# Vision transformer layer: patch embedding, grouped attention, quantised gated feed-forward

A Trainium2 kernel in raw Bass, and a series of changes to it. Each change is traced through the code, then its result is given.

The kernel embeds image patches, normalises them, runs attention with four key/value heads, adds the residual, and then runs a quantised gated feed-forward over groups of 512 tokens. In the attention phase the tensor, scalar, vector and Pool engines each run the same step sequence through `over_images`: unrolled lead-in steps, a hardware loop over pairs of images, and unrolled lead-out steps. One step works on several images at once, from `x + 3` for the input split down to `x + -1` for the output projection, and the sync engine issues the loads, transposes and stores in its own unrolled loop. Buffers such as `xt`, `x_parts` and `h1` alternate by image parity, and two `shared` PSUM banks serve the six `JOBS` in turn, with `take_bank` making the tensor engine wait until the previous user of the bank has been read. Ordering between engines comes from counting semaphores, whose thresholds in the attention phase are mostly computed from the image number.

## The inputs

The reference program's inputs, by name, type and shape:

~~~text
x: float32 [32, 3, 224, 224]
L0_tok_W: float32 [256, 588]
L0_tok_b: float32 [256]
L0_attn_wq: float32 [256, 256]
L0_attn_wk: float32 [256, 64]
L0_attn_wv: float32 [256, 64]
L0_attn_wo: float32 [256, 256]
L0_ffn_clip_x: float32 [1]
L0_ffn_clip_down: float32 [1]
L0_ffn_w_gate: float32 [704, 256]
L0_ffn_w_up: float32 [704, 256]
L0_ffn_w_down: float32 [256, 704]
~~~

## The kernel

This version passes the check below. Parts that the changes do not touch are left out, as marked.

~~~python
from contextlib import ExitStack
import numpy as np
import concourse.bass as bass
from concourse import mybir
F32 = mybir.dt.float32
BF16 = mybir.dt.bfloat16
FP16 = mybir.dt.float16
INT8 = mybir.dt.int8
ALU = mybir.AluOpType
ACT = mybir.ActivationFunctionType
AX = mybir.AxisListType
P = 128
IMAGES, CHANNELS, PATCH, GRID = 32, 3, 14, 16
TOKENS = GRID * GRID
TB = TOKENS // P
D = 256
DC = D // P
K_PATCH = CHANNELS * PATCH * PATCH
KC = -(-(K_PATCH + 1) // P)
K_LAST = K_PATCH + 1 - (KC - 1) * P
HEADS, KV, HD = 16, 4, 16
GROUPS = HEADS // KV
QK = HEADS + KV
QKV_COLS = (HEADS + 2 * KV) * HD
I = 704
IM = -(-I // P)
IH = I - (IM - 1) * P
EPS = 1e-5
QMAX = 127.0
PARTS = ((0, 0), (0, 1), (1, 0))
ROUND = 1.5 * 2.0 ** 23
MASKED = -1e30
FAR = 60000.0
W_UNIT = 64.0
M_UNIT = 64.0
SCALE = HD ** -0.5
PAIRS_U = 6
PAIRS_S = HEADS // 2
UNIT_TILES = [(0, 0), (1, 0), (1, 1)]
GT = 512
NG = IMAGES * TOKENS // GT
GTT = GT // P
A_HALVES = ((0, 3 * GT), (3 * GT, (IM - 1) * GT + GT // 2))
A_COLS = (IM - 1) * GT + GT // 2
POOL_M = (1, 4)
DVE_M = (0, 2, 3, 5)
class Image:
    def __init__(self, pair, offset):
        self.pair, self.offset = pair, offset
        self.known = isinstance(pair, int)
        self.n = 2 * pair + offset
        self.parity = offset % 2
        self.half = pair + offset // 2
    def __add__(self, k):
        return Image(self.pair, self.offset + k)
    def exists(self):
        return not self.known or 0 <= self.n < IMAGES
FIRST_LOOPED, LOOPED_PAIRS = 4, (IMAGES - 8) // 2
LEAD_IN = [Image(0, n) for n in range(-2, FIRST_LOOPED)]
LEAD_OUT = [Image(0, n) for n in range(FIRST_LOOPED + 2 * LOOPED_PAIRS, IMAGES + 1)]
def over_images(eng, step):
    for x in LEAD_IN:
        step(x)
    with eng.Fori(0, LOOPED_PAIRS) as i:
        step(Image(i, FIRST_LOOPED))
        step(Image(i, FIRST_LOOPED + 1))
    for x in LEAD_OUT:
        step(x)
def wait(eng, sem, value):
    if isinstance(value, int) and value <= 0:
        return
    eng.wait_ge(sem, value)
JOBS = [("patch", 0), ("o_t", 0), ("o_t", 1), ("qkv", 0), ("qkv", 1), ("out", 0)]
PLACE = {"patch": 2, "qkv": 2, "o_t": -1, "out": -1}
PER_IMAGE = {"patch": 1, "qkv": 2, "o_t": 2, "out": 1}
def vit_layer(nc, x_t, w_emb, w_qkv, w_o, w_gate, w_up, w_down, clips, rope, eye, tri, out):
    with ExitStack() as ctx:
        def sem(name):
            return ctx.enter_context(nc.semaphore(name))
        def sb(name, shape, dt):
            return ctx.enter_context(nc.sbuf_tensor(name, shape, dt))
        act_all = sb("act_all", [P, NG * A_COLS], F32)
        wg_t = sb("wg_t", [P, DC, I], BF16)[:, :, :]
        wu_t = sb("wu_t", [P, DC, I], BF16)[:, :, :]
        wd_t = sb("wd_t", [P, IM, D], BF16)
        w_scale = sb("w_scale", [P, 2 * IM + DC], F32)
# ... lines 87 to 94 left out
        H_AT = NG * A_COLS - IMAGES * TB * D
        h_all = act_all[:, H_AT:NG * A_COLS]
        at = [0]
        def part(cols, dt=F32, rows=P):
            words = cols if dt == F32 else cols // 2
            view = act_all[0:rows, at[0]:at[0] + words]
            at[0] += words
            assert at[0] <= H_AT
            return view if dt == F32 else view.bitcast(dt)
# ... lines 104 to 168 left out
        pair = [ctx.enter_context(nc.psum_tensor(f"pair{k}", [P, 1024], F32)) for k in range(4)]
# ... lines 170 to 177 left out
        waits_passed = sem("waits_passed")
        consts_ready = sem("consts_ready")
        prep = sem("prep")
        weights_quantised = sem("weights_quantised")
        weights_turned = sem("weights_turned")
        weights_ready = sem("weights_ready")
        xt_loaded = [sem("xt_loaded0"), sem("xt_loaded1")]
        weights_high = sem("weights_high")
        weights_split = sem("weights_split")
        x_high_ready = sem("x_high_ready")
        x_low_ready = sem("x_low_ready")
        on_high_ready = sem("on_high_ready")
        done = {k: sem(f"{k}_done") for k in PLACE}
        read = {k: sem(f"{k}_read") for k in PLACE}
        max_turned = [sem("max_turned0"), sem("max_turned1")]
        first_turned = [sem("first_turned0"), sem("first_turned1")]
        second_turned = [sem("second_turned0"), sem("second_turned1")]
        on_low_ready = sem("on_low_ready")
        on_turned = [sem("on_turned0"), sem("on_turned1")]
        stats_done = sem("stats_done")
        var_ready = sem("var_ready")
        rstd_ready = sem("rstd_ready")
        h_high_ready = sem("h_high_ready")
        h_low_ready = sem("h_low_ready")
        h_turned = [sem("h_turned0"), sem("h_turned1")]
        centre_done = sem("centre_done")
# ... lines 204 to 252 left out
        CONSTS, FFN_WEIGHTS = 16 * 6, 16 * 7
        out_rows = out.rearrange("b (t p) e -> p b t e", p=P)
        out_grp = out.rearrange("(g a) (t p) e -> p g (a t) e", p=P, a=2)
        def fence(eng):
            eng.sem_inc(waits_passed, 1)
        def h_of(img, tb=None):
            if tb is None:
                return h_all[:, bass.ds(img.n * (TB * D), TB * D)]
            return h_all[:, bass.ds(img.n * (TB * D) + tb * D, D)]
        block = ctx.enter_context(nc.Block())
        @block.sync
        def _(sp):
            def load_x(par, n):
                sp.dma_start(xt[par], x_t[n]).then_inc(xt_loaded[par], 16)
# ... lines 267 to 275 left out
            for natural, w in ((gate_n, w_gate), (up_n, w_up)):
# ... lines 277 to 279 left out
                for half in range(2):
                    sp.dma_start(natural[IH * half:IH * (half + 1), IM - 1, :],
                                 w[full:I, :]).then_inc(ffn_loaded, 16)
            def store_h1(n, k):
                sp.wait_ge(read["out"], n + 1)
                sp.dma_start(out_rows[:, bass.ds(n, 1)] if not isinstance(n, int) else out_rows[:, n:n + 1],
                             h1[k].rearrange("p (a t) e -> p a t e", a=1)).then_inc(h1_stored[k], 16)
            sp.dma_start(down_n, w_down.rearrange("(c p) i -> p c i", p=P)).then_inc(ffn_loaded, 16)
            def next_x(n):
                sp.wait_ge(x_high_ready, n - 1)
                sp.wait_ge(x_low_ready, n - 1)
                load_x(n % 2, n)
            def turn_h(n):
                sp.wait_ge(h_low_ready, n + 1)
                if n > 0:
                    sp.wait_ge(done["qkv"], n * 2)
                sp.dma_start_transpose(h_t.rearrange("p s b c t -> p (s b c) t"),
                                       h_parts.rearrange("p s e -> p (s e)")).then_inc(h_turned[n % 2], 16)
            def turn_max(n):
                sp.wait_ge(high_ready, n + 1)
                if n > 0:
                    sp.wait_ge(unit_scored, n * PAIRS_U)
                sp.dma_start_transpose(max_op.rearrange("p b g t -> p (b g) t"),
                                       max_stack.rearrange("p b h k -> p (b h k)")).then_inc(max_turned[n % 2], 16)
            def turn_stack(n):
                sp.wait_ge(stack_copied, n + 1)
                sp.wait_ge(low_ready, n + 1)
                sp.wait_ge(max_ready, n + 1)
                if n >= 2:
                    sp.wait_ge(scored, (n - 1) * PAIRS_S)
                for first, last, turned in ((4, 10, first_turned), (0, 4, second_turned)):
                    for tb in range(TB):
                        sp.dma_start_transpose(
                            qk_op[n % 2][:, first:last, tb * P:(tb + 1) * P],
                            stacks[n % 2][:, tb, 2 * first:2 * last, :].rearrange("p h k -> p (h k)")
                        ).then_inc(turned[n % 2], 16)
            def turn_on(n):
                sp.wait_ge(on_low_ready, n + 1)
                if n > 0:
                    sp.wait_ge(done["out"], n)
                sp.dma_start_transpose(on_t.rearrange("p s b c t -> p (s b c) t"),
                                       on_parts.rearrange("p s e -> p (s e)")).then_inc(on_turned[n % 2], 16)
            def step(x):
                v, z, y, w = (x + 5).exists(), (x + 2).exists(), (x + 1).exists(), (x + -1).exists()
                if z:
                    turn_h(x.n + 2)
                if w:
                    turn_on(x.n - 1)
                if v:
                    next_x(x.n + 5)
                if w:
                    store_h1(x.n - 1, (x.n - 1) % 2)
                if y:
                    turn_stack(x.n + 1)
                if z:
                    turn_max(x.n + 2)
            next_x(2)
            for n in range(-2, IMAGES + 1):
                step(Image(0, n))
            for k in range(2):
                sp.wait_ge(h1_stored[k], 8 * IMAGES)
            def turn_x(g, k):
                if g == 0:
                    sp.wait_ge(xq_first_ready, 1)
                else:
                    sp.wait_ge(xq_ready, g)
                if g >= 2:
                    sp.wait_ge(up_done, (g - 1) * IM)
                sp.dma_start_transpose(xq_t[k].rearrange("p b c t -> p (b c) t"),
                                       xq[k].rearrange("p t e -> p (t e)")).then_inc(xq_turned[k], 16)
            for g in range(NG):
                turn_x(g, g % 2)
            for k in range(2):
                sp.wait_ge(xq_turned[k], 8 * NG)
            sp.wait_ge(act_ready, len(DVE_M) * NG)
            sp.wait_ge(act_by_pool, len(POOL_M) * NG)
            def load_g(g, slot):
                sp.dma_start(h_in[slot], out_grp[:, g]).then_inc(g_loaded[slot], 16)
            def store_g(turn, slot, load=True):
                g = 4 * turn + slot
                sp.wait_ge(y_ready, g + 1)
                sp.dma_start(out_grp[:, g], h_in[slot]).then_inc(y_stored[slot], 16)
                if load:
                    other = (slot + 2) % 4
                    sp.wait_ge(y_stored[other], 16 * (turn if slot < 2 else turn + 1))
                    load_g(g + 2, other)
            for g in range(4):
                load_g(g, g)
            for g in range(4):
                store_g(0, g, load=(g >= 2))
            with sp.Fori(1, NG // 4 - 1) as i:
                for slot in range(4):
                    store_g(i, slot)
            for slot in range(4):
                store_g(NG // 4 - 1, slot, load=(slot < 2))
            for slot in range(4):
                sp.wait_ge(y_stored[slot], 16 * (NG // 4))
        @block.tensor
        def _(pe):
            def take_bank(img, job):
                at = JOBS.index(job)
                x, back = img + -PLACE[job[0]], 2
                while back < 4 * len(JOBS):
                    turn, place = divmod(at - back, len(JOBS))
                    kind, nth = JOBS[place]
                    last = x + (PLACE[kind] + turn)
                    if last.exists():
                        wait(pe, read[kind], last.n * PER_IMAGE[kind] + (nth + 1))
                        break
                    back += 2
                return shared[at % 2]
            def patch(x, tb):
                z = x + 2
                b = shared[JOBS.index(("patch", 0)) % 2][:, tb * D:(tb + 1) * D]
                if tb == 0:
                    take_bank(z, ("patch", 0))
                if x.known and z.n == 0 and tb == 0:
                    pe.wait_ge(weights_split, 1)
                if tb == 0:
                    pe.wait_ge(x_high_ready, z.n + 1)
                    pe.wait_ge(x_low_ready, z.n + 1)
                xs = x_parts[z.parity]
                for c in range(KC):
                    k = P if c < KC - 1 else K_LAST
                    for sx, sw in PARTS:
                        mm = pe.matmul(b, xs[0:k, sx, c, tb * P:(tb + 1) * P], we[0:k, sw, c, :],
                                       start=(c == 0 and (sx, sw) == PARTS[0]),
                                       stop=(c == KC - 1 and (sx, sw) == PARTS[-1]))
                if tb == TB - 1:
                    mm.then_inc(done["patch"], 1)
            def project(x, tb):
                z = x + 2
                b = take_bank(z, ("qkv", tb))
                pe.wait_ge(h_turned[z.parity], z.half * 16 + 16)
                if x.known and z.n == 0 and tb == 0:
                    pe.wait_ge(weights_split, 3)
                for c in range(DC):
                    for sx, sw in PARTS:
                        mm = pe.matmul(b[:, 0:QKV_COLS], h_t[:, sx, tb, c, :], wqkv[:, sw, c, :],
                                       start=(c == 0 and (sx, sw) == PARTS[0]),
                                       stop=(c == DC - 1 and (sx, sw) == PARTS[-1]))
                mm.then_inc(done["qkv"], 1)
            def unit_pair(x, p):
                y = x + 1
                qt, kt = UNIT_TILES[p // 2]
                if x.known and y.n == 0 and p == 0:
                    pe.wait_ge(weights_ready, 2)
                if p == 0:
                    pe.wait_ge(max_turned[y.parity], y.half * 16 + 16)
                wait(pe, unit_reduced, y.n * PAIRS_U + p)
                for g in range(GROUPS):
                    for j in range(2):
                        kv = 2 * (p % 2) + j
                        rows = slice(32 * kv, 32 * kv + 32)
                        mm = pe.matmul(max_bank[j][:, g * P:(g + 1) * P], max_op[rows, qt, g, :],
                                       max_op[rows, kt, 4, :], start=True, stop=(qt != kt), skip_group_check=True)
                if qt == kt:
                    halves = (slice(0, 64), slice(64, 128)) if p % 2 == 0 else (slice(64, 128), slice(0, 64))
# ... lines 438 to 443 left out
            def score_pair(x, i):
# ... lines 445 to 453 left out
                for rows, b in zip(halves, st_bank):
                    mm = pe.matmul(b[:, TOKENS:3 * P], op[rows, k, P:TOKENS], op[rows, pair_, P:TOKENS],
                                   start=True, stop=True)
                mm.then_inc(scored, 1)
            def attend(x, half):
# ... lines 459 to 464 left out
                p = probs[half].rearrange("p (g h) k s -> p g h k s", g=2)
                for kv in range(KV):
                    pe.matmul(b[32 * kv:32 * kv + 32, :].rearrange("p (g t) -> p g t", g=2), v[:, 0, kv, :],
                              p[:, :, kv, 0:2, :].rearrange("p g k s -> p g (k s)"), start=True, stop=False,
                              skip_group_check=True)
                for kv in range(KV):
                    mm = pe.matmul(b[32 * kv:32 * kv + 32, :].rearrange("p (g t) -> p g t", g=2)[:, :, P:TOKENS],
                                   v[:, 1, kv, :], p[:, :, kv, 2, :], start=False, stop=True,
                                   skip_group_check=True)
                mm.then_inc(pv_done, 1)
            def o_turn(x, tb):
                w = x + -1
                b = take_bank(w, ("o_t", tb))
                if tb == 0:
                    pe.wait_ge(o_copied, w.n * 2 + 2)
                for g in range(GROUPS):
                    mm = pe.transpose(b[:, g * P:(g + 1) * P], o_sb[:, g, tb * P:(tb + 1) * P], eye_f)
                mm.then_inc(done["o_t"], 1)
            def out_project(x):
                w = x + -1
                b = take_bank(w, ("out", 0))
                pe.wait_ge(on_turned[w.parity], w.half * 16 + 16)
                for tb in range(TB):
                    for c in range(DC):
                        for sx, sw in PARTS:
                            mm = pe.matmul(b[:, tb * D:(tb + 1) * D], on_t[:, sx, tb, c, :],
                                           wo[:, sw, c, :], start=(c == 0 and (sx, sw) == PARTS[0]),
                                           stop=(c == DC - 1 and (sx, sw) == PARTS[-1]))
                mm.then_inc(done["out"], 1)
            def turn_weights(k):
                pe.wait_ge(weights_quantised, k + 1)
                if k < 2:
                    for c in range(DC):
# ... lines 498 to 518 left out
            def centre_weights():
                pe.wait_ge(consts_ready, 1)
                for c in range(DC):
                    mm = pe.matmul(bank[2][:, 0:QKV_COLS], ones, raw_wqkv[:, c, :], start=(c == 0),
                                   stop=(c == DC - 1))
                mm.then_inc(centre_done, 1)
            centre_weights()
            def step(x):
                z, y, w = (x + 2).exists(), (x + 1).exists(), (x + -1).exists()
                X = x.exists()
                if z:
                    patch(x, 0)
                if w:
                    attend(x + -1, 1)
                if z:
                    patch(x, 1)
                if X:
                    score_pair(x, 0)
                if y:
                    unit_pair(x, 0)
                if X:
                    score_pair(x, 1)
                if w:
                    o_turn(x, 0)
                if w:
                    o_turn(x, 1)
                if X:
                    score_pair(x, 2)
                if y:
                    unit_pair(x, 1)
                if X:
                    score_pair(x, 3)
                if y:
                    unit_pair(x, 2)
                if z:
                    project(x, 0)
                if X:
                    score_pair(x, 4)
                if y:
                    unit_pair(x, 3)
                if z:
                    project(x, 1)
                if X:
                    attend(x, 0)
                    score_pair(x, 5)
                if y:
                    unit_pair(x, 4)
                if X:
                    score_pair(x, 6)
                if w:
                    out_project(x)
                if y:
                    unit_pair(x, 5)
                if X:
                    score_pair(x, 7)
                if x.known and x.n == -2:
                    turn_weights(0)
                    turn_weights(1)
                    turn_weights(2)
            over_images(pe, step)
            def spread_peak(col):
                pe.matmul(bank[1][:, 0:P], small[:, col:col + 1].to_broadcast([P, P]), eye_k[:, :],
                          start=True, stop=True, skip_group_check=True).then_inc(peak_spread, 1)
            pe.wait_ge(scales, 1)
            spread_peak(4)
            def gate_up(half, k):
# ... lines 585 to 587 left out
                for m in range(IM):
                    slot = m % 3
                    for b, w, signal in ((bank[2 + slot], wg_t, gate_done), (bank[5 + slot], wu_t, up_done)):
                        if signal is gate_done:
                            wait(pe, silu_ready, g * IM + (m - 2))
                        elif m in POOL_M:
                            wait(pe, up_copied, g * len(POOL_M) + POOL_M.index(m))
                        else:
                            wait(pe, act_ready, g * len(DVE_M) + (DVE_M.index(m) - 1))
                        if m < IM - 1:
                            for c in range(DC):
# ... lines 599 to 610 left out
            with pe.Fori(1, NG // 2) as i:
                gate_up(i, 0)
                gate_up(i, 1)
            pe.wait_ge(act_ready, len(DVE_M) * NG)
            pe.wait_ge(up_copied, len(POOL_M) * NG)
            pe.wait_ge(silu_ready, IM * NG)
            pe.wait_ge(act_peak, 1)
            spread_peak(8)
            def down(g, k):
                if not isinstance(g, int) or g >= 2:
                    pe.wait_ge(down_scaled, g - 1)
                for m in range(IM):
                    if m % 3 == 0:
                        pe.wait_ge(aq_ready, g * 2 + (m // 3 + 1))
                    for t in range(GTT):
# ... lines 626 to 629 left out
                        else:
                            rows, o = slice(IH * (t // 2), IH * (t // 2) + IH), m * GT + (t % 2) * P
                            lhs, rhs = aq[k][rows, o:o + P], wd_t[rows, m, :]
                        mm = pe.matmul(b, lhs, rhs, start=(m == 0 and t % 2 == 0), stop=(m == IM - 1),
                                       skip_group_check=True)
                mm.then_inc(down_done, 1)
            down(0, 0)
# ... lines 637 to 641 left out
        def _(act):
            def embedded(x):
                z = x + 2
                act.wait_ge(done["patch"], z.n + 1)
                fence(act)
                act.activation(h_of(z), shared[JOBS.index(("patch", 0)) % 2][:, :],
                               ACT.Copy, scale=1.0 / W_UNIT).then_inc(read["patch"], 1)
                wait(act, h_turned[z.parity - 1], (z + -1).half * 16 + 16)
                act.wait_ge(read["patch"], z.n + 1)
                fence(act)
                act.activation(h_parts[:, 0], h_of(z), ACT.Copy).then_inc(h_high_ready, 1)
            def x_high(x):
                v = x + 3
                act.wait_ge(xt_loaded[v.parity], v.half * 16 + 16)
                wait(act, done["patch"], v.n - 1)
                act.activation(x_parts[v.parity][:, 0], xt[v.parity], ACT.Copy).then_inc(x_high_ready, 1)
            def projected(x, tb):
                z = x + 2
                act.wait_ge(done["qkv"], z.n * 2 + (tb + 1))
                if tb == 0:
                    act.wait_ge(rstd_ready, z.n + 1)
                    wait(act, rot_a_ready, z.n)
                    wait(act, rot_b_ready, z.n)
                    wait(act, v_ready, z.n)
                act.activation(qkv[:, tb, :], shared[JOBS.index(("qkv", tb)) % 2][:, 0:QKV_COLS],
                               ACT.Copy, scale=rstd[:, tb:tb + 1]).then_inc(read["qkv"], 1)
            def values(x):
                y = x + 1
                act.wait_ge(read["qkv"], y.n * 2 + 2)
                wait(act, pv_done, y.n * 2 - 2)
                act.activation(v_aug[y.parity][:, :, :, 0:HD],
                               qkv[:, :, QK * HD:QKV_COLS].rearrange("p b (h d) -> p b h d", h=KV),
                               ACT.Copy).then_inc(v_ready, 1)
            def high(x):
# ... lines 676 to 681 left out
            def exp_pair(x, i):
# ... lines 683 to 686 left out
                act.activation(probs[i // 4][:, o:o + 2, 0:3, :].rearrange("p h k s -> p h (k s)"),
                               pair[1][:, :].rearrange("p (h c) -> p h c", h=2)[:, :, 0:3 * P],
                               ACT.Exp, scale=SCALE).then_inc(exp_done, 1)
            def o_copy(img, b):
                act.wait_ge(pv_done, img.n * 2 + (b + 1))
                if b == 0:
                    wait(act, done["o_t"], img.n * 2)
                act.activation(o_sb[:, 2 - 2 * b:4 - 2 * b, :].rearrange("p g t -> p (g t)"), o_bank[b][:, :],
                               ACT.Copy).then_inc(o_copied, 1)
            def on_high(x):
                w = x + -1
                act.wait_ge(read["o_t"], w.n * 2 + 2)
                wait(act, on_turned[w.parity - 1], (w + -1).half * 16 + 16)
                act.activation(on_parts[:, 0], on.rearrange("p b e -> p (b e)"), ACT.Copy).then_inc(on_high_ready, 1)
            def weights_turned_copy():
                for k, t in enumerate((wg_t, wu_t)):
                    act.wait_ge(weights_turned, k + 1)
                    for c in range(DC):
                        op = act.activation(t[:, c, :], bank[2 + 2 * k + c][:, 0:I // 2].bitcast(BF16), ACT.Copy)
                op.then_inc(weights_ready, 1)
# ... lines 707 to 716 left out
            def step(x):
                v, z, y, w = (x + 3).exists(), (x + 2).exists(), (x + 1).exists(), (x + -1).exists()
                X = x.exists()
                if w:
                    o_copy(x + -1, 1)
                if z:
                    embedded(x)
                if X:
                    exp_pair(x, 0)
                    exp_pair(x, 1)
                if y:
                    values(x)
                if X:
                    exp_pair(x, 2)
                if v:
                    x_high(x)
                if X:
                    exp_pair(x, 3)
                if w:
                    on_high(x)
                if X:
                    exp_pair(x, 4)
                if z:
                    projected(x, 0)
                    projected(x, 1)
                if X:
                    exp_pair(x, 5)
                    o_copy(x, 0)
                    exp_pair(x, 6)
                    exp_pair(x, 7)
                if z:
                    high(x)
                if x.known and x.n == -2:
                    weights_turned_copy()
            over_images(act, step)
            act.activation(small[:, 14:15], small[:, 0:1], ACT.Silu)
            def widen_first():
                act.wait_ge(x_first_quantised, 1)
                act.activation(xq[0].rearrange("p t e -> p (t e)"), x8[0], ACT.Copy).then_inc(xq_first_ready, 1)
            def copy_up(g, m):
                j = POOL_M.index(m)
                act.wait_ge(up_done, g * IM + (m + 1))
                wait(act, act_by_pool, g * len(POOL_M) + (j - 1))
                act.activation(up_sb[j], bank[5 + m % 3][:, :], ACT.Copy, scale=gate_scale[:, IM + m:IM + m + 1]
                               ).then_inc(up_copied, 1)
            def pass_b(half, k):
                g = 2 * half + k
                for m in range(IM):
                    cols = GT if m < IM - 1 else GT // 2
                    act.wait_ge(gate_done, g * IM + (m + 1))
                    if m in POOL_M:
                        wait(act, act_by_pool, g * len(POOL_M) + POOL_M.index(m))
                    else:
                        wait(act, act_ready, g * len(DVE_M) + (DVE_M.index(m) - 1))
                    act.activation(silu[m % 3][:, 0:cols], bank[2 + m % 3][:, 0:cols], ACT.Silu,
                                   scale=gate_scale[:, m:m + 1]).then_inc(silu_ready, 1)
# ... lines 773 to 796 left out
        def _(pool):
            def mask(x, r):
                pool.wait_ge(exp_done, x.n * PAIRS_S + (r + 1))
                fence(pool)
                p = diagonals[r // 4][:, 4 * (r % 4):4 * (r % 4) + 4, :]
                pool.affine_select(out=p, in_=p, pattern=[[0, 4], [1, P]], compare_op=ALU.is_ge,
                                   fill=0.0, base=0, channel_multiplier=-1).then_inc(masked, 1)
            def rotate(x):
                z = x + 2
                pool.wait_ge(read["qkv"], z.n * 2 + 2)
                wait(pool, qk_ready, z.n)
                pool.tensor_tensor(rot_a, qk_of_qkv, rope_s[:, 0].to_broadcast([P, TB, QK, HD]),
                                   ALU.mult).then_inc(rot_a_ready, 1)
            def rotate_cross(x):
                z = x + 2
                pool.wait_ge(read["qkv"], z.n * 2 + 2)
                wait(pool, qk_ready, z.n)
                for half in range(2):
# ... lines 815 to 817 left out
                                            rope_s[:, 1, :, :, to].to_broadcast([P, TB, QK, 8]), ALU.mult)
                op.then_inc(rot_b_ready, 1)
            def flat(t):
                return t.rearrange("p b h d -> p (b h d)")
            def add_rotated(x):
                z = x + 2
                wait(pool, high_ready, z.n)
                wait(pool, low_ready, z.n)
                pool.wait_ge(rot_b_ready, z.n + 1)
                pool.wait_ge(rot_a_ready, z.n + 1)
                pool.tensor_tensor(flat(qk), flat(rot_a), flat(rot_b), ALU.add).then_inc(qk_ready, 1)
            def x_low(v):
                pool.wait_ge(x_high_ready, v.n + 1)
                pool.tensor_tensor(x_parts[v.parity][:, 1], xt[v.parity], x_parts[v.parity][:, 0],
                                   ALU.subtract).then_inc(x_low_ready, 1)
            def power(ready, n, to, of, signal, rows=None):
                pool.wait_ge(ready, n + 1)
                if rows is not None:
                    wait(pool, rows, n * 2)
                pool.tensor_tensor(to, of, neg_half, ALU.pow).then_inc(signal, 1)
            pool.wait_ge(consts_ready, 1)
            def step(x):
                v, z, w = (x + 3).exists(), (x + 2).exists(), (x + -1).exists()
                X = x.exists()
                if z:
                    power(var_ready, (x + 2).n, rstd, var, rstd_ready, read["qkv"])
                if X:
                    mask(x, 0)
                    mask(x, 1)
                    mask(x, 2)
                    mask(x, 3)
                if v:
                    x_low(x + 3)
                if X:
                    mask(x, 4)
                if z:
                    rotate_cross(x)
                if X:
                    mask(x, 5)
                if z:
                    rotate(x)
                if X:
                    mask(x, 6)
                if z:
                    add_rotated(x)
                if X:
                    mask(x, 7)
                if w:
                    power(var2_ready, (x + -1).n, rstd2s, var2, rstd2_ready)
# ... lines 867 to 882 left out
            def multiply(g, m):
                j = POOL_M.index(m)
                pool.wait_ge(up_copied, g * len(POOL_M) + (j + 1))
                pool.wait_ge(silu_ready, g * IM + (m + 1))
                o = g * A_COLS + m * GT
                pool.tensor_tensor(act_all[:, o:o + GT], up_sb[j], silu[m % 3], ALU.mult).then_inc(act_by_pool, 1)
# ... lines 889 to 891 left out
            for k in range(2):
                pool.wait_ge(h1_stored[k], 8 * IMAGES)
            for g in range(NG):
                if g + 2 < NG:
# ... lines 896 to 901 left out
        def _(dve):
            steps = [0]
            def link(op):
                steps[0] += 1
                op.then_inc(prep, 1)
                dve.wait_ge(prep, steps[0])
            def weights_low(nth, parts, raw_):
                dve.wait_ge(weights_high, nth)
                flat_ = "p c e -> p (c e)"
                dve.scalar_tensor_tensor(parts[:, 1].rearrange(flat_), raw_.rearrange(flat_), W_UNIT,
                                         parts[:, 0].rearrange(flat_), ALU.mult, ALU.subtract).then_inc(
                                             weights_split, 1)
# ... lines 914 to 948 left out
            FFN = ((gate_n, gate_q, IM), (up_n, up_q, IM), (down_n, down_q, DC))
# ... lines 950 to 987 left out
                    for tb in range(TB):
                        n_ = heads.stop - heads.start
                        op = dve.tensor_copy(
                            stack[:, tb, heads, first:first + 32].rearrange("p h (a d) -> p h a d", a=2),
                            max_stack[:, tb, heads, 0:16].rearrange("p h (a d) -> p h a d", a=1).to_broadcast(
                                [P, n_, 2, 16]))
                op.then_inc(stack_copied, 1)
            def reduce_pair(x, p):
                y = x + 1
                to = [row_max[:, 0, :], row_max1[:, 0, :], row_max1[:, 1, :]][p // 2]
                first = 2 * (p % 2)
                dve.wait_ge(unit_scored, y.n * PAIRS_U + (p + 1))
                dve.tensor_reduce(to.rearrange("p (g k) -> p k g", g=GROUPS)[:, first:first + 2, :],
                                  pair[2][:, :].rearrange("p (k g t) -> p k g t", k=2, g=GROUPS), AX.X,
                                  ALU.max).then_inc(unit_reduced, 1)
            def merge_maxima(x):
                y = x + 1
                dve.wait_ge(unit_reduced, y.n * PAIRS_U + PAIRS_U)
                dve.tensor_tensor(row_max[:, 1, :], row_max1[:, 0, :], row_max1[:, 1, :], ALU.max).then_inc(
                    max_merged, 1)
            def maxima_to_stack(x):
                y = x + 1
                dve.wait_ge(max_merged, y.n + 1)
                dve.tensor_scalar(stacks[y.parity][:, :, 0:HEADS, 48], row_max, 1.0 / M_UNIT, None, ALU.mult).then_inc(
                    max_ready, 1)
            def h_low(x):
                z = x + 2
                dve.wait_ge(h_high_ready, z.n + 1)
                dve.tensor_tensor(h_parts[:, 1], h_of(z), h_parts[:, 0], ALU.subtract).then_inc(h_low_ready, 1)
            def turned_down():
                dve.wait_ge(weights_turned, 3)
                dve.tensor_copy(wd_t[:, 0:4, :].rearrange("p m h -> p (m h)"), bank[6][:, :].bitcast(BF16))
                dve.tensor_copy(wd_t[:, 4:6, :].rearrange("p m h -> p (m h)"), bank[7][:, 0:D].bitcast(BF16))
                dve.tensor_copy(down_row[:, :], bank[7][:, D:2 * D]).then_inc(weights_ready, 1)
            def norm_stats(x):
                z = x + 2
                dve.wait_ge(read["patch"], z.n + 1)
                fence(dve)
                for tb in range(TB):
                    dve.bn_stats(stats[:, tb, :], h_of(z, tb)).then_inc(stats_done, 1)
            def norm_moments(x):
                z = x + 2
                dve.wait_ge(stats_done, z.n * 5 + 2)
                fence(dve)
                for tb in range(TB):
                    dve.bn_aggr(mv[:, tb, :], stats[:, tb, :]).then_inc(stats_done, 1)
            def norm_var(x):
                z = x + 2
                dve.wait_ge(stats_done, z.n * 5 + 4)
                wait(dve, rstd_ready, z.n)
                dve.tensor_scalar(var, mv[:, :, 1], EPS, W_UNIT * W_UNIT, ALU.add, ALU.mult).then_inc(var_ready, 1)
                dve.engine_nop().then_inc(stats_done, 1)
            def o_sums(x, tb):
                w = x + -1
                dve.wait_ge(done["o_t"], w.n * 2 + (tb + 1))
                o = shared[JOBS.index(("o_t", tb)) % 2][:, :].rearrange("p (h d) -> p h d", h=HEADS)
                dve.reciprocal(sums[:, tb], o[:, :, HD:HD + 1]).then_inc(sums_ready, 1)
            def o_normalise(x, tb):
# ... lines 1046 to 1051 left out
                dve.tensor_tensor(on[:, tb, :].rearrange("p (h d) -> p h d", h=HEADS), o[:, :, 0:HD],
                                  sums[:, tb].to_broadcast([P, HEADS, HD]),
                                  ALU.mult).then_inc(read["o_t"], 1)
            def residual(x):
                w = x + -1
                wait(dve, h1_stored[w.parity], w.half * 16)
                dve.wait_ge(done["out"], w.n + 1)
                fence(dve)
                dve.scalar_tensor_tensor(h1[w.parity].rearrange("p b e -> p (b e)"),
                                         shared[JOBS.index(("out", 0)) % 2][:, :], 1.0 / W_UNIT, h_of(w),
                                         ALU.mult, ALU.add).then_inc(read["out"], 1)
            def on_low(x):
                w = x + -1
                dve.wait_ge(on_high_ready, w.n + 1)
                dve.tensor_tensor(on_parts[:, 1], on.rearrange("p b e -> p (b e)"), on_parts[:, 0],
                                  ALU.subtract).then_inc(on_low_ready, 1)
            def norm2_stats(x):
                w = x + -1
                dve.wait_ge(read["out"], w.n + 1)
                fence(dve)
                for tb in range(TB):
                    dve.bn_stats(stats2[:, tb, :], h1[w.parity][:, tb, :]).then_inc(stats2_done, 1)
# ... lines 1074 to 1079 left out
            def norm2_var(x):
                w = x + -1
                dve.wait_ge(stats2_done, w.n * 5 + 4)
                dve.tensor_scalar(var2, mv2[:, :, 1], EPS, None, ALU.add).then_inc(var2_ready, 1)
                dve.engine_nop().then_inc(stats2_done, 1)
# ... lines 1085 to 1090 left out
            def peak_of(x):
# ... lines 1092 to 1094 left out
                dve.tensor_reduce(peak[:, bass.ds(w.n, 1)], h_of(w), AX.X, ALU.max,
                                  apply_absolute_value=True).then_inc(peak_ready, 1)
            def step(x):
                z, y, w = (x + 2).exists(), (x + 1).exists(), (x + -1).exists()
                if z:
                    norm_stats(x)
                if w:
                    o_sums(x, 0)
                    o_normalise(x, 0)
                    o_sums(x, 1)
                    o_normalise(x, 1)
                if z:
                    h_low(x)
                    norm_moments(x)
                    norm_var(x)
                if x.known and x.n == -2:
                    quantise_weights(0)
                    quantise_weights(1)
                    quantise_weights(2)
                if y:
                    reduce_pair(x, 0)
                    reduce_pair(x, 1)
                if w:
                    on_low(x)
                if y:
                    reduce_pair(x, 2)
                    reduce_pair(x, 3)
                    reduce_pair(x, 4)
                if w:
                    residual(x)
                if y:
                    reduce_pair(x, 5)
                    merge_maxima(x)
                    maxima_to_stack(x)
                if w:
                    norm2_stats(x)
                    norm2_moments(x)
                    norm2_var(x)
                if z:
                    low(x)
                    fill_stack(x)
                if w:
                    normalise2(x)
                    peak_of(x)
                if x.known and x.n == -2:
                    turned_down()
            over_images(dve, step)
            dve.wait_ge(peak_ready, IMAGES)
            dve.tensor_reduce(small[:, 4:5], peak[:, 0:IMAGES], AX.X, ALU.max).then_inc(scales, 1)
            dve.wait_ge(peak_spread, 1)
            link(dve.tensor_reduce(small[:, 5:6], bank[1][:, 0:P], AX.X, ALU.max))
# ... lines 1146 to 1159 left out
            def act_peak_of(g, part_):
                first, last = ((0, 3), (3, IM))[part_]
                cols = min(last * GT, A_COLS) - first * GT
                dve.wait_ge(act_by_pool, g * len(POOL_M) + (part_ + 1))
                dve.wait_ge(act_ready, g * len(DVE_M) + 2 * (part_ + 1))
                fence(dve)
                dve.tensor_reduce(peak[:, bass.ds(2 * g + part_, 1)],
# ... lines 1167 to 1176 left out
            for k in range(2):
                dve.wait_ge(h1_stored[k], 8 * IMAGES)
            pass_b(0)
            with dve.Fori(1, NG) as g:
# ... lines 1181 to 1204 left out
            def add_h(g, slot):
                dve.wait_ge(down_scaled, g + 1)
                y = h_in[slot].rearrange("p t e -> p (t e)")
                dve.tensor_tensor(y, y, scaled, ALU.add).then_inc(y_ready, 1)
            def pass_c(turn, slot, ahead=True):
                g, k = 4 * turn + slot, slot % 2
                scale_down(g, k)
                if ahead:
                    quantise(g + 2, k, 0)
                dve.wait_ge(g_loaded[slot], turn * 16 + 16)
                add_h(g, slot)
                if ahead:
                    quantise(g + 2, k, 1)
# ... lines 1218 to 1228 left out
def kernel(**inputs):
# ... lines 1230 to 1239 left out
    def by_rows(m):
        return m.reshape(DC, P, -1).transpose(1, 0, 2)
# ... lines 1242 to 1256 left out
    for name, v in ins.items():
        v = np.ascontiguousarray(v)
        arrays[name] = v
        args.append(nc.dram_tensor(name, v.shape, mybir.dt.from_np(v.dtype), kind="ExternalInput").ap())
    args.append(nc.dram_tensor("out", (IMAGES, TOKENS, D), F32, kind="ExternalOutput").ap())
# ... lines 1262 to 1265 left out
~~~

## The check

Each version is built for the chip and then run in the instruction-level simulator with its race detector on. The run must end, and the outputs must be finite and agree with the reference within bounds. A version can fail by a data race (a PSUM bank conflict among them), a semaphore race, a deadlock, NaN or inf, wrong values, a read of memory that it has not written, or a refusal by the build. The simulator fills memory that was never written with NaN and refuses most reads of bytes that still belong to an earlier tile.

## Change 1, to the kernel above

This one passes the check and is taken as given; some later changes start from it.

~~~diff
--- before.py
+++ after.py
@@ -55,9 +55,9 @@
         return Image(self.pair, self.offset + k)
     def exists(self):
         return not self.known or 0 <= self.n < IMAGES
-FIRST_LOOPED, LOOPED_PAIRS = 4, (IMAGES - 8) // 2
-LEAD_IN = [Image(0, n) for n in range(-2, FIRST_LOOPED)]
-LEAD_OUT = [Image(0, n) for n in range(FIRST_LOOPED + 2 * LOOPED_PAIRS, IMAGES + 1)]
+FIRST_STEP, FIRST_LOOPED, LOOPED_PAIRS = -3, 6, (IMAGES - 10) // 2
+LEAD_IN = [Image(0, n) for n in range(FIRST_STEP, FIRST_LOOPED)]
+LEAD_OUT = [Image(0, n) for n in range(FIRST_LOOPED + 2 * LOOPED_PAIRS, IMAGES + 3)]
 def over_images(eng, step):
     for x in LEAD_IN:
         step(x)
@@ -71,7 +71,7 @@
         return
     eng.wait_ge(sem, value)
 JOBS = [("patch", 0), ("o_t", 0), ("o_t", 1), ("qkv", 0), ("qkv", 1), ("out", 0)]
-PLACE = {"patch": 2, "qkv": 2, "o_t": -1, "out": -1}
+PLACE = {("patch", 0): 2, ("qkv", 0): 2, ("qkv", 1): 2, ("o_t", 0): -1, ("o_t", 1): -1, ("out", 0): -1}
 PER_IMAGE = {"patch": 1, "qkv": 2, "o_t": 2, "out": 1}
 def vit_layer(nc, x_t, w_emb, w_qkv, w_o, w_gate, w_up, w_down, clips, rope, eye, tri, out):
     with ExitStack() as ctx:
@@ -187,8 +187,8 @@
         x_high_ready = sem("x_high_ready")
         x_low_ready = sem("x_low_ready")
         on_high_ready = sem("on_high_ready")
-        done = {k: sem(f"{k}_done") for k in PLACE}
-        read = {k: sem(f"{k}_read") for k in PLACE}
+        done = {k: sem(f"{k}_done") for k in PER_IMAGE}
+        read = {k: sem(f"{k}_read") for k in PER_IMAGE}
         max_turned = [sem("max_turned0"), sem("max_turned1")]
         first_turned = [sem("first_turned0"), sem("first_turned1")]
         second_turned = [sem("second_turned0"), sem("second_turned1")]
@@ -378,11 +378,11 @@
         def _(pe):
             def take_bank(img, job):
                 at = JOBS.index(job)
-                x, back = img + -PLACE[job[0]], 2
+                x, back = img + -PLACE[job], 2
                 while back < 4 * len(JOBS):
                     turn, place = divmod(at - back, len(JOBS))
                     kind, nth = JOBS[place]
-                    last = x + (PLACE[kind] + turn)
+                    last = x + (PLACE[JOBS[place]] + turn)
                     if last.exists():
                         wait(pe, read[kind], last.n * PER_IMAGE[kind] + (nth + 1))
                         break
@@ -652,6 +652,8 @@
                 act.activation(h_parts[:, 0], h_of(z), ACT.Copy).then_inc(h_high_ready, 1)
             def x_high(x):
                 v = x + 3
+                if v.known and v.n == 0:
+                    return
                 act.wait_ge(xt_loaded[v.parity], v.half * 16 + 16)
                 wait(act, done["patch"], v.n - 1)
                 act.activation(x_parts[v.parity][:, 0], xt[v.parity], ACT.Copy).then_inc(x_high_ready, 1)
@@ -827,6 +829,8 @@
                 pool.wait_ge(rot_a_ready, z.n + 1)
                 pool.tensor_tensor(flat(qk), flat(rot_a), flat(rot_b), ALU.add).then_inc(qk_ready, 1)
             def x_low(v):
+                if v.known and v.n == 0:
+                    return
                 pool.wait_ge(x_high_ready, v.n + 1)
                 pool.tensor_tensor(x_parts[v.parity][:, 1], xt[v.parity], x_parts[v.parity][:, 0],
                                    ALU.subtract).then_inc(x_low_ready, 1)
@@ -997,6 +1001,8 @@
                 to = [row_max[:, 0, :], row_max1[:, 0, :], row_max1[:, 1, :]][p // 2]
                 first = 2 * (p % 2)
                 dve.wait_ge(unit_scored, y.n * PAIRS_U + (p + 1))
+                if p == 0:
+                    wait(dve, max_ready, y.n)
                 dve.tensor_reduce(to.rearrange("p (g k) -> p k g", g=GROUPS)[:, first:first + 2, :],
                                   pair[2][:, :].rearrange("p (k g t) -> p k g t", k=2, g=GROUPS), AX.X,
                                   ALU.max).then_inc(unit_reduced, 1)
~~~

## Change 2, to the kernel above

~~~diff
--- before.py
+++ after.py
@@ -71,7 +71,7 @@
         return
     eng.wait_ge(sem, value)
 JOBS = [("patch", 0), ("o_t", 0), ("o_t", 1), ("qkv", 0), ("qkv", 1), ("out", 0)]
-PLACE = {"patch": 2, "qkv": 2, "o_t": -1, "out": -1}
+ROLE = {"patch": 2, "qkv": 2, "o_t": -1, "out": -1}
 PER_IMAGE = {"patch": 1, "qkv": 2, "o_t": 2, "out": 1}
 def vit_layer(nc, x_t, w_emb, w_qkv, w_o, w_gate, w_up, w_down, clips, rope, eye, tri, out):
     with ExitStack() as ctx:
@@ -187,8 +187,8 @@
         x_high_ready = sem("x_high_ready")
         x_low_ready = sem("x_low_ready")
         on_high_ready = sem("on_high_ready")
-        done = {k: sem(f"{k}_done") for k in PLACE}
-        read = {k: sem(f"{k}_read") for k in PLACE}
+        done = {k: sem(f"{k}_done") for k in ROLE}
+        read = {k: sem(f"{k}_read") for k in ROLE}
         max_turned = [sem("max_turned0"), sem("max_turned1")]
         first_turned = [sem("first_turned0"), sem("first_turned1")]
         second_turned = [sem("second_turned0"), sem("second_turned1")]
@@ -376,23 +376,25 @@
                 sp.wait_ge(y_stored[slot], 16 * (NG // 4))
         @block.tensor
         def _(pe):
-            def take_bank(img, job):
+            def take_bank(x, job):
                 at = JOBS.index(job)
-                x, back = img + -PLACE[job[0]], 2
-                while back < 4 * len(JOBS):
+                back = 2
+                while True:
                     turn, place = divmod(at - back, len(JOBS))
                     kind, nth = JOBS[place]
-                    last = x + (PLACE[kind] + turn)
-                    if last.exists():
-                        wait(pe, read[kind], last.n * PER_IMAGE[kind] + (nth + 1))
+                    img = x + (ROLE[kind] + turn)
+                    if img.exists():
+                        wait(pe, read[kind], img.n * PER_IMAGE[kind] + (nth + 1))
                         break
                     back += 2
+                    if turn < -3:
+                        break
                 return shared[at % 2]
             def patch(x, tb):
                 z = x + 2
                 b = shared[JOBS.index(("patch", 0)) % 2][:, tb * D:(tb + 1) * D]
                 if tb == 0:
-                    take_bank(z, ("patch", 0))
+                    take_bank(x, ("patch", 0))
                 if x.known and z.n == 0 and tb == 0:
                     pe.wait_ge(weights_split, 1)
                 if tb == 0:
@@ -409,7 +411,7 @@
                     mm.then_inc(done["patch"], 1)
             def project(x, tb):
                 z = x + 2
-                b = take_bank(z, ("qkv", tb))
+                b = take_bank(x, ("qkv", tb))
                 pe.wait_ge(h_turned[z.parity], z.half * 16 + 16)
                 if x.known and z.n == 0 and tb == 0:
                     pe.wait_ge(weights_split, 3)
@@ -474,7 +476,7 @@
                 mm.then_inc(pv_done, 1)
             def o_turn(x, tb):
                 w = x + -1
-                b = take_bank(w, ("o_t", tb))
+                b = take_bank(x, ("o_t", tb))
                 if tb == 0:
                     pe.wait_ge(o_copied, w.n * 2 + 2)
                 for g in range(GROUPS):
@@ -482,7 +484,7 @@
                 mm.then_inc(done["o_t"], 1)
             def out_project(x):
                 w = x + -1
-                b = take_bank(w, ("out", 0))
+                b = take_bank(x, ("out", 0))
                 pe.wait_ge(on_turned[w.parity], w.half * 16 + 16)
                 for tb in range(TB):
                     for c in range(DC):
~~~

The change renames `PLACE` to `ROLE`, passes `take_bank` the step `x` instead of the job's image, and ends its search on `turn < -3`. Two things are to be checked: whether each caller's `x` makes `take_bank` wait for the latest earlier job in that `shared` bank, and whether the new exit ends the search without passing over an existing image whose read must be awaited.

`patch` and `project` work on `z = x + 2`; `o_turn` and `out_project` on `w = x + -1`. The old line formed `img + -PLACE[job[0]]`, which is `z - 2` or `w + 1`: `x` each time. All four callers now pass `x`, and `ROLE` holds the same numbers. Going back by 2 through `JOBS` keeps the bank `at % 2`, and the tensor engine's step issues jobs in that order, so the first existing image found is the bank's latest earlier user. For `("out", 0)` at x = 32, qkv image 34 is passed over and o_t image 31 gives a wait for 63.

`turn` falls by one every three tries, and `turn < -3` breaks only after an entry of turn -4 was tried. At `back = 6` stands the caller's own job one image earlier, so from image 1 on three tries suffice. For image 0, patch and the first qkv have no predecessor, the second qkv finds patch 0, and o_t and out at x = 1 find qkv 2, patch 3 and qkv 3. No wait is lost.

Verdict: it passes the check.

Result: the version passed the check.

## Change 3, on top of change 2

~~~diff
--- before.py
+++ after.py
@@ -319,23 +319,20 @@
                     sp.wait_ge(done["out"], n)
                 sp.dma_start_transpose(on_t.rearrange("p s b c t -> p (s b c) t"),
                                        on_parts.rearrange("p s e -> p (s e)")).then_inc(on_turned[n % 2], 16)
-            def step(x):
-                v, z, y, w = (x + 5).exists(), (x + 2).exists(), (x + 1).exists(), (x + -1).exists()
-                if z:
-                    turn_h(x.n + 2)
-                if w:
-                    turn_on(x.n - 1)
-                if v:
-                    next_x(x.n + 5)
-                if w:
-                    store_h1(x.n - 1, (x.n - 1) % 2)
-                if y:
-                    turn_stack(x.n + 1)
-                if z:
-                    turn_max(x.n + 2)
             next_x(2)
             for n in range(-2, IMAGES + 1):
-                step(Image(0, n))
+                if n + 2 < IMAGES:
+                    turn_h(n + 2)
+                if n >= 1:
+                    turn_on(n - 1)
+                if n + 5 < IMAGES:
+                    next_x(n + 5)
+                if n >= 1:
+                    store_h1(n - 1, (n - 1) % 2)
+                if 0 <= n + 1 < IMAGES:
+                    turn_stack(n + 1)
+                if n + 2 < IMAGES:
+                    turn_max(n + 2)
             for k in range(2):
                 sp.wait_ge(h1_stored[k], 8 * IMAGES)
             def turn_x(g, k):
~~~

The change removes the sync engine's `step` function and writes its calls inline, with integer comparisons on `n` in place of `exists()`. Two things are to be checked: whether each comparison admits exactly the images from 0 to `IMAGES - 1` over the whole range of `n`, and whether `turn_h`, `turn_on`, `next_x`, `store_h1`, `turn_stack` and `turn_max` keep their order and arguments.

The loop runs `n` from -2 to 32, and `Image(0, n).n` equals `n`. `n + 2` starts at 0, so `n + 2 < IMAGES` admits images 0 to 31 for `turn_h` and `turn_max`. `n + 5` starts at 3, so `n + 5 < IMAGES` admits 3 to 31, and `next_x(2)` before the loop supplies 2. `n >= 1` gives `n - 1` from 0, and the largest `n`, 32, gives 31, so `turn_on` and `store_h1` need no upper bound. `n + 1` starts at -1 and ends at 33; `0 <= n + 1 < IMAGES` cuts both ends for `turn_stack`.

The six calls stand in the order `turn_h`, `turn_on`, `next_x`, `store_h1`, `turn_stack`, `turn_max`, the order of the removed `step`, with arguments equal to its `x.n` expressions. The waits inside them therefore block the sync queue at the same points. `store_h1` runs 16 times for each parity and adds 256 to each `h1_stored[k]`, which is what `8 * IMAGES` awaits after the loop.

Verdict: it passes the check.

Result: the version passed the check.

## Change 4, on top of change 1

~~~diff
--- before.py
+++ after.py
@@ -333,8 +333,7 @@
                     turn_stack(x.n + 1)
                 if z:
                     turn_max(x.n + 2)
-            next_x(2)
-            for n in range(-2, IMAGES + 1):
+            for n in range(FIRST_STEP, IMAGES + 3):
                 step(Image(0, n))
             for k in range(2):
                 sp.wait_ge(h1_stored[k], 8 * IMAGES)
@@ -1001,8 +1000,6 @@
                 to = [row_max[:, 0, :], row_max1[:, 0, :], row_max1[:, 1, :]][p // 2]
                 first = 2 * (p % 2)
                 dve.wait_ge(unit_scored, y.n * PAIRS_U + (p + 1))
-                if p == 0:
-                    wait(dve, max_ready, y.n)
                 dve.tensor_reduce(to.rearrange("p (g k) -> p k g", g=GROUPS)[:, first:first + 2, :],
                                   pair[2][:, :].rearrange("p (k g t) -> p k g t", k=2, g=GROUPS), AX.X,
                                   ALU.max).then_inc(unit_reduced, 1)
~~~

The change starts the sync engine's loop at `FIRST_STEP`, runs it to `IMAGES + 2`, drops the separate `next_x(2)`, and removes the `max_ready` wait from `reduce_pair`. Two things are to be checked: whether `maxima_to_stack` has read `row_max` before the next image's `reduce_pair` overwrites it, and whether image 2 is loaded exactly once, after image 0's `x_high_ready` and `x_low_ready`.

`maxima_to_stack` reads `row_max` and raises `max_ready`; the next image's `reduce_pair` with p = 0 writes `row_max[:, 0, :]`. That reduction waits for `unit_scored` at `y.n * PAIRS_U + 1`, the first pair scored by `unit_pair`, and `unit_pair` with p = 0 waits for `max_turned[y.parity]` at `y.half * 16 + 16`. On the sync queue `turn_max` for image n + 1 follows `turn_stack(n)` in one step, and `turn_stack(n)` first waits for `max_ready` at n + 1. The read of image n's maxima is thus complete before the transpose, the scores and the new write. The removed wait repeated an order that this chain supplies.

At n = -3 the sync step finds image 2 at `x + 5`, while images -1, -2 and -4 do not exist, so it consists of `next_x(2)` alone. That call waits for `x_high_ready` and `x_low_ready` at 1, image 0's counts, before it writes `xt[0]`. Later steps start at image 3, and steps 33 and 34 are empty, so image 2 is loaded once, bringing `xt_loaded[0]` to the 32 that `x_high` awaits.

Verdict: it passes the check.

Result: the version passed the check.

## Change 5, on top of change 1

~~~diff
--- before.py
+++ after.py
@@ -334,7 +334,7 @@
                 if z:
                     turn_max(x.n + 2)
             next_x(2)
-            for n in range(-2, IMAGES + 1):
+            for n in range(FIRST_STEP, IMAGES + 3):
                 step(Image(0, n))
             for k in range(2):
                 sp.wait_ge(h1_stored[k], 8 * IMAGES)
~~~

The change makes the sync engine's loop run from `FIRST_STEP` to `IMAGES + 2`, keeping the `next_x(2)` call before it. Two things are to be checked: whether each image is loaded exactly once, so that `xt_loaded` matches the counts `x_high` awaits, and whether no load writes an `xt` buffer while `x_high` or `x_low` may still read it.

Before the loop, `next_x(2)` waits for `x_high_ready` and `x_low_ready` at 1 and issues `load_x(0, 2)`, which writes `xt[0]` and adds 16 to `xt_loaded[0]`. The loop now begins at n = -3, where `x + 5` is image 2 and exists while images -1, -2 and -4 do not. That step is therefore `next_x(2)` once more, and image 2 is loaded twice.

Image 0's load brings `xt_loaded[0]` to 16, and the two loads of image 2 to 32 and 48. The second call repeats waits that are already met: 1 on both counts shows only that image 0's load was consumed. Nothing waits for 32 between the transfers. The Trainium skill's page "DMA: Bandwidth & Descriptors" states that a shared queue or engine does not order two DMAs' writes, so write races write on `xt[0]`.

Both transfers carry the same bytes, but the count is a second fault: `x_high` of image 4 waits for 48, reached without image 4's load. That comes later; the adjacent loads race first.

Verdict: it fails with a data race.

Result: the version failed with a data race.

~~~text
RaceCondition: Single-core race (core 0)
WRITE(act_all) without proper synchronization with prior op WRITE(act_all) that updates xt_loaded0 to 32, but this WRITE only waited on xt_loaded0 >= 16. Both are SDMA packets (numbered per (queue, engine) ring, over the whole run, in the order their producers registered them): prior is packets on HWDGE queue of SP (qSPDynamicHW) engines 0,1,2,3,4,5,6,7,8,9,10,11,12,13,14,15 (#16 on engine 0); current is packets on HWDGE queue of SP (qSPDynamicHW) engines 0,1,2,3,4,5,6,7,8,9,10,11,12,13,14,15 (#17 on engine 0): same ring (engine 0), but no packet from #16 up to (not including) #17 carries DMB  [cut]
[cut]
~~~
